# A change to a kernel

A Trainium2 kernel in raw Bass. Each change is traced through the code before it is run; then its result is given, and at the end why.

## The inputs

The reference program's inputs, by name, type and shape:

~~~text
x: float32 [2, 2048, 512]
condB_tauraws: float32 [2]
cond_256: float32 [2, 128]
condB_bn2: float32 [2]
cond_1024: float32 [2, 512]
itok_B_0_30: int32 [2]
itok_B_0_8: int32 [2]
itok_B_0_7: int32 [2]
L0_cond_tau_ctx: float32 []
L0_cond_Wg: float32 [512, 1024]
L0_cond_bg: float32 [512]
L0_cond_Wn1: float32 [128, 512]
L0_cond_bn1: float32 [128]
L0_cond_Wsoma: float32 [512, 512]
L0_cond_bsoma: float32 [512]
L0_cond_Wtemp: float32 [512, 512]
L0_cond_btemp: float32 [512]
L0_cond_Wout: float32 [512, 512]
L0_cond_gamma: float32 [512]
L0_cond_beta: float32 [512]
L1_cond_W: float32 [32, 512, 512]
L1_cond_b: float32 [32, 512]
L2_cond_W1: float32 [10, 512, 128]
L2_cond_b1: float32 [10, 128]
L2_cond_W2: float32 [10, 128, 512]
L2_cond_b2: float32 [10, 512]
L2_cond_gamma: float32 [10, 512]
L2_cond_beta: float32 [10, 512]
L3_cond_weight: float32 [8, 512, 512]
L3_cond_bias: float32 [8, 512]
~~~

## The kernel

This version passes the check below. Parts that the changes do not touch are left out, as marked.

~~~python
from contextlib import ExitStack
import concourse.bass as bass
from concourse import mybir
P = 128
BLK = 512
ALU = mybir.AluOpType
ACT = mybir.ActivationFunctionType
F32 = mybir.dt.float32
F32R = mybir.dt.float32r
I32 = mybir.dt.int32
EPS = 1e-5
def after(engine, semaphore, count):
    if not isinstance(count, int) or count > 0:
        engine.wait_ge(semaphore, count)
def residual_chain_kernel(nc: bass.Bass, t: dict, out: bass.AP):
    B, SEQ, E = t["x"].shape
    NC = E // P
    NBLK = B * SEQ // BLK
    PER_SEQ = SEQ // BLK
    TILES = BLK // P
# ... lines 21 to 26 left out
    x1_tiles = nc.dram_tensor("x1_scratch", (NBLK * TILES, P, E), F32, kind="Internal").ap()
    with ExitStack() as ctx:
        def sb(name, shape, dt=F32):
            return ctx.enter_context(nc.sbuf_tensor(name, shape, dt))
        def sem(name):
            return ctx.enter_context(nc.semaphore(name))
# ... lines 33 to 39 left out
        x_h, x_l = sb("x_h", [P, NC, BLK], F32R), sb("x_l", [P, NC, BLK], F32R)
        x_t = sb("x_t", [P, NC, BLK])
# ... lines 42 to 52 left out
        x_again, normed = stage_a[:, 0:2, :], stage_a[:, 2:4, :]
# ... lines 54 to 67 left out
        keep = sb("keep", [P, NBLK + 1])
        stats = sb("stats", [P, TILES, 6])
# ... lines 70 to 77 stand in the diff
        pt = [ctx.enter_context(nc.psum_tensor(f"pt{i}", [P, 512], F32)) for i in range(2)]
        pc = [ctx.enter_context(nc.psum_tensor(f"pc{i}", [P, 512], F32)) for i in range(2)]
# ... lines 80 to 82 left out
        x1_out = [sem(f"x1_out{s}") for s in range(2)]
# ... lines 84 to 98 left out
        xlo, ctx_scan, ctx_carry, ctx_lo, h1_lo, s_prod, s_lo, gated, prods, traces, tr_carry = (
            sem(n) for n in ("xlo", "ctx_scan", "ctx_carry", "ctx_lo", "h1_lo", "s_prod", "s_lo",
                             "gated", "prods", "traces", "tr_carry"))
        blended, temp_lo, ln_stats, ln_mv, ln_centred, x1_ready = (
            sem(n) for n in ("blended", "temp_lo", "ln_stats", "ln_mv", "ln_centred", "x1_ready"))
        pool_step, ln_rstd = sem("pool_step"), sem("ln_rstd")
# ... lines 105 to 110 left out
        (y_lo, x2_lo, hid_lo, ln2_stats, ln2_mv, x3_sum, x3_lo, out_ready) = (
            sem(n) for n in ("y_lo", "x2_lo", "hid_lo", "ln2_stats", "ln2_mv", "x3_sum", "x3_lo",
                             "out_ready"))
        ln2_rstd = sem("ln2_rstd")
# ... lines 115 to 129 left out
        def tile_of(tiles, i, j):
            return tiles[bass.ds(i * TILES + j, 1)].rearrange("a p e -> (a p) e")
# ... lines 132 to 143 left out
        def w_dest(n, k):
            if n == 0:
                return (w[:, :, :].rearrange("p a b -> p (a b)") for w in (wn1_h, wn1_l))
            h, lo, at = [None, (ws_h, ws_l, 0), (wg_h, wg_l, 0), (wg_h, wg_l, NC), (wt_h, wt_l, 0),
                         (wo_h, wo_l, 0)][n]
            return h[:, at + k, :], lo[:, at + k, :]
        @block.sync
        def _(sp):
            def load_weight(n):
                _, src, raw = L0W[n]
                if n == 3:
                    sp.wait_ge(w_turned, W_BEFORE[2])
                if n in (4, 5):
                    sp.wait_ge(w_turned, W_BEFORE[n])
                sp.dma_start(raw[:, :, :], src).then_inc(weight_in[n], 16)
            def load_x(i, j):
# ... lines 160 to 170 stand in the diff
            load_weight(1)
            load_x(0, 2)
# ... lines 173 to 175 left out
            def step(i, prev, nxt):
                if nxt:
                    load_x(i + 1, 0)
                    load_x(i + 1, 1)
                if prev:
                    j = i - 1
                    load_again(j, 0)
                    load_again(j, 1)
                if nxt:
                    load_x(i + 1, 2)
# ... lines 186 to 193 stand in the diff
            load_x(1, 0)
            load_x(1, 1)
# ... lines 196 to 199 left out
            sp.wait_ge(w_turned, W_BEFORE[5] + W_COUNT[5])
            step(1, True, True)
            with sp.Fori(2, NBLK - 1) as i:
                step(i, True, True)
            step(NBLK - 1, True, False)
            sp.wait_ge(idx_in, 48)
            which = [sp.value_load(idx[0:1, n:n + 1], min_val=0, max_val=m)
# ... lines 207 to 215 left out
            with nc.allow_non_contiguous_dma(reason="bias columns, a few hundred words"):
                for b in range(B):
                    sp.dma_start(seq["b1"][:, b, :], cols_of(t["L1_cond_b"], cat(b))).then_inc(lw_in[b], 16)
                    sp.dma_start(seq["lb1"][:, b, 0:1], cols_of(t["L2_cond_b1"], lang(b))).then_inc(lw_in[b], 16)
                    for n, src in (("b2", "L2_cond_b2"), ("gamma2", "L2_cond_gamma"), ("beta2", "L2_cond_beta")):
                        sp.dma_start(seq[n][:, b, :], cols_of(t[src], lang(b))).then_inc(lw_in[b], 16)
            def load_l1(b):
                if b == 0:
                    sp.wait_ge(temp_lo, NBLK * NC)
                else:
                    sp.wait_ge(v_turned, NC)
                sp.dma_start(stage_b[:, :, :], t["L1_cond_W"][bass.ds(cat(b), 1)].rearrange(
                    "a (k p) o -> p (a k) o", p=P)).then_inc(l1_in[b], 16)
            def load_l2(b):
                sp.wait_ge(v_hi, V_ALL * b + V_L2)
                sp.wait_ge(v_lo, V_ALL * b + V_L2)
                sp.wait_ge(bias_mm, b + 1)
# ... lines 233 to 237 left out
            def load_l3(b):
                sp.wait_ge(v_hi, V_ALL * b + V_L3)
                sp.wait_ge(v_lo, V_ALL * b + V_L3)
                sp.dma_start(stage_b[:, :, :], t["L3_cond_weight"][bass.ds(subj(b), 1)].rearrange(
                    "a (k p) c -> p (a k) c", p=P)).then_inc(l3_in[b], 16)
            def load_b3(b):
                sp.wait_ge(prods, NBLK * NC * D)
                sp.dma_start(mod[:, b, :], t["L3_cond_bias"][bass.ds(subj(b), 1), :].rearrange(
                    "a c -> (a c)").partition_broadcast(P)).then_inc(lw_in[b], 16)
            def load_y(i, j):
                after(sp, ty_done, i * TILES + (j - 1))
                sp.dma_start(x_tok[:, j % 2, :], tile_of(x1_tiles, i, j)).then_inc(y_in[j % 2], 16)
            def store_out(j, k):
                sp.wait_ge(out_ready, j * TILES + k + 1)
                sp.dma_start(tile_of(out_tiles, j, k), ctx_t[:, k % 2, :]).then_inc(out_done[k % 2], 16)
# ... lines 253 to 255 left out
            step(NBLK, True, False)
            load_l2(0)
            load_l3(0)
            for s in range(2):
                sp.wait_ge(x1_out[s], 16 * 2 * NBLK)
            for k in range(TILES):
                load_y(0, k)
            def step2(i, prev, nxt):
                if nxt:
                    load_y(i + 1, 0)
                    load_y(i + 1, 1)
                if prev:
                    store_out(i - 1, 0)
                    store_out(i - 1, 1)
                    store_out(i - 1, 2)
                    store_out(i - 1, 3)
                if nxt:
                    load_y(i + 1, 2)
                    load_y(i + 1, 3)
            step2(0, False, True)
            load_l1(1)
            step2(1, True, True)
            with sp.Fori(2, PER_SEQ) as i:
                step2(i, True, True)
# ... lines 280 to 282 left out
            with sp.Fori(PER_SEQ + 1, NBLK - 1) as i:
# ... lines 284 to 286 left out
            for s in range(2):
                sp.wait_ge(out_done[s], 16 * 2 * NBLK)
        @block.gpsimd
        def _(pool):
# ... lines 291 to 305 left out
                pool.dma_start(idx[0:1, 2 * n:2 * n + 2], t[src].rearrange("(a k) -> a k", a=1)).then_inc(idx_in, 16)
            nc.gpsimd.memset(ident[:, :], 0.0).then_inc(pool_step, 1)
# ... lines 308 to 348 stand in the diff
                n = len(pairs)
                for q, (ah, al, bh, bl) in enumerate(pairs):
# ... lines 351 to 359 left out
            def out_cols(m):
                return slice(m * P, (m + 1) * P)
# ... lines 362 to 375 left out
            def turn_x(i, k):
                pe.wait_ge(x_in[k % 2], (i * 2 + (k // 2 + 1)) * 16)
                if k == 0:
# ... lines 379 to 385 stand in the diff
                pe.wait_ge(xlo, i * TILES + TILES)
                product(pt[0][:, :], [(wn1_h[:, c, :], wn1_l[:, c, :], x_h[:, c, :], x_l[:, c, :])
                                      for c in range(NC)]).then_inc(h1_mm, 1)
            def soma_product(i):
                for m in range(NC):
# ... lines 391 to 395 left out
                    product(pc[m % 2][:, :], [(ws_h[:, c, o], ws_l[:, c, o], x_h[:, c, :], x_l[:, c, :])
# ... lines 397 to 417 left out
            def temp_product(j):
                for c in range(NC):
                    pe.wait_ge(temp_hi, j * NC + (c + 1))
                    pe.wait_ge(temp_lo, j * NC + (c + 1))
                    for m in range(NC):
                        if c == 0:
                            after(pe, ln_centred, j * TILES + (m - 3))
                        o = out_cols(m)
                        nc.tensor.matmul(pm[m][:, :], wt_h[:, c, o], t_h[:, c, :], start=(c == 0), stop=False)
                        nc.tensor.matmul(pm[m][:, :], wt_h[:, c, o], t_l[:, c, :], start=False, stop=False)
                        last = nc.tensor.matmul(pm[m][:, :], wt_l[:, c, o], t_h[:, c, :], start=False,
                                                stop=(c == NC - 1))
                        if c == NC - 1:
                            last.then_inc(wt_mm, 1)
            def out_product(j, k):
                if k == 0:
                    pe.wait_ge(gate_t, j * NC + NC)
                    pe.wait_ge(s_hi, j * NC + NC)
                    pe.wait_ge(s_lo, j * NC + NC)
# ... lines 437 to 454 stand in the diff
                turn_x(0, k)
            prepare(1)
# ... lines 457 to 466 left out
            for k in range(TILES):
                turn_x(1, k)
# ... lines 469 to 478 stand in the diff
            def beta_product(b):
                pe.wait_ge(v_eye, 2 * b + 1)
                if b == 0:
                    pe.wait_ge(ln_centred, NBLK * TILES)
                    pe.wait_ge(xlo, NBLK * TILES)
# ... lines 484 to 486 left out
                for m in range(NC):
                    for c in range(NC):
                        last = nc.tensor.matmul(pt[1][:, 2 * m:2 * m + 1], stage_b[:, c, out_cols(m)],
                                                cols["beta0"][:, c:c + 1], start=(c == 0), stop=(c == NC - 1))
                last.then_inc(bias_mm, 1)
            def turn_l3(b):
# ... lines 493 to 499 left out
                for k in range(NC):
                    if k >= 2:
# ... lines 502 to 508 stand in the diff
                    pe.wait_ge(y_lo, i * TILES + (k - 1))
                turn(pt[k % 2], [x_tok[:, k % 2, out_cols(c)] for c in range(NC)]).then_inc(ty_done, 1)
            def l1_product(i, b, m):
# ... lines 512 to 520 left out
                product(pc[m % 2][:, :], [(wh[:, c, o], wl[:, c, o], x_h[:, c, :], x_l[:, c, :])
                                          for c in range(NC)]).then_inc(l1_mm, 1)
            def w1_product(i, b):
                pe.wait_ge(x2_hi, i * NC + NC)
                pe.wait_ge(x2_lo, i * NC + NC)
                wh, wl = w1_w(b)
                product(pc[0][:, :], [(wh[:, c, :], wl[:, c, :], c_h[:, c, :], c_l[:, c, :])
                                      for c in range(NC)]).then_inc(w1_mm, 1)
            def xx_product(i, b, k):
# ... lines 530 to 533 left out
                tok = out_cols(k)
                turn(pm[k], [x_t[:, c, tok] for c in range(NC)], stop=False)
                wh, wl = w2_w(b)
                nc.tensor.matmul(pm[k][:, :], h_h[:, tok], wh, start=False, stop=False, skip_group_check=True)
# ... lines 538 to 545 stand in the diff
                        pe.wait_ge(x3_sum, j * NC + (c - 1))
                    turn(pt[c % 2], [stage_a[:, k, out_cols(c)] for k in range(TILES)]).then_inc(tn_done, 1)
            def l3_product(j, b, k):
                if k == 0:
                    pe.wait_ge(x3_hi, j * NC + NC)
                    pe.wait_ge(x3_lo, j * NC + NC)
                pe.wait_ge(n2_done, j * TILES + (k + 1))
                tok = out_cols(k)
                wh, wl = l3_w(b)
                product(pm[k][:, :], [(t_h[:, c, tok], t_l[:, c, tok], wh[:, c, :], wl[:, c, :])
                                      for c in range(NC)]).then_inc(l3_mm, 1)
            def step2(i, b, bp, prev, nxt):
# ... lines 558 to 577 stand in the diff
            beta_product(0)
            turn_l3(0)
            split_done(V_ALL)
            pe.wait_ge(z_t, NBLK * NC)
            for k in range(TILES):
                turn_y(0, k)
# ... lines 584 to 590 left out
            split_done(2 * V_ALL)
            step2(PER_SEQ, 1, 0, True, True)
# ... lines 593 to 599 stand in the diff
        def _(act):
# ... lines 601 to 606 left out
            def copy_x(i, k):
                tok = slice(k * P, (k + 1) * P)
# ... lines 609 to 612 left out
                src = pt[k % 2][:, :].rearrange("p (c q) -> p c q", c=NC)
                nc.scalar.activation(x_h[:, :, tok], src, ACT.Identity)
                nc.scalar.activation(x_t[:, :, tok], src, ACT.Identity).then_inc(xcopy, 1)
# ... lines 616 to 620 left out
            def hidden(i):
                act.wait_ge(h1_mm, i + 1)
                after(act, h1_lo, i)
                nc.scalar.activation(h1[:, :], pt[0][:, :], ACT.Gelu, bias=col_bn1[:, 0:1]).then_inc(h1_gelu, 1)
# ... lines 625 to 636 left out
            def gates(j):
                gate_tanh(j, 0)
                gate_tanh(j, 1)
                gated_soma_hi(j, 0)
                gate_tanh(j, 2)
                gated_soma_hi(j, 1)
                gate_tanh(j, 3)
                gated_soma_hi(j, 2)
                gated_soma_hi(j, 3)
# ... lines 646 to 671 left out
            def trace_part(i):
# ... lines 673 to 678 left out
                temporal_hi(i, 1)
# ... lines 680 to 697 stand in the diff
            act.wait_ge(consts_v, 1)
# ... lines 699 to 706 left out
            mod_tanh(0)
# ... lines 708 to 713 stand in the diff
            with act.Fori(2, NBLK - 1) as i:
                step(i, True)
            step(NBLK - 1, False)
# ... lines 717 to 721 left out
            def l2_l3_hi(b):
# ... lines 723 to 727 left out
                for k in range(NC):
                    act.wait_ge(v_turned, b * NC + k + 1)
                    nc.scalar.activation(l3_w(b)[0][:, k, :], pt[k % 2][:, :], ACT.Identity).then_inc(v_hi, 1)
            def copy_y(i, k):
                tok = slice(k * P, (k + 1) * P)
                act.wait_ge(ty_done, i * TILES + (k + 1))
                if k == 0:
                    after(act, l1_mm, i * NC)
                nc.scalar.activation(x_h[:, :, tok], pt[k % 2][:, :].rearrange("p (c q) -> p c q", c=NC),
                                     ACT.Identity).then_inc(y_hi, 1)
            def x2_parts(i, b, m):
                act.wait_ge(l1_mm, i * NC + (m + 1))
                after(act, w1_mm, i)
                nc.scalar.activation(c_h[:, m, :], pc[m % 2][:, :], ACT.Identity, bias=seq["b1"][:, b, m:m + 1])
# ... lines 742 to 747 stand in the diff
                                     bias=seq["beta_b2"][:, b, m:m + 1]).then_inc(x2_all, 1)
            def x3_hi_part(j, m):
                after(act, l3_mm, j * TILES)
                act.wait_ge(x3_sum, j * NC + (m + 1))
                nc.scalar.activation(t_h[:, m, :], gate[:, m % 2, :], ACT.Identity).then_inc(x3_hi, 1)
            def relu_part(i, b):
                act.wait_ge(w1_mm, i + 1)
                after(act, hid_lo, i)
                nc.scalar.activation(h1[:, :], pc[0][:, :], ACT.Relu, bias=seq["lb1"][:, b, 0:1]).then_inc(relu_done, 1)
                act.wait_ge(relu_done, i + 1)
# ... lines 758 to 770 stand in the diff
                x2_parts(i, b, 2)
                if prev:
# ... lines 773 to 789 stand in the diff
            for k in range(TILES):
                copy_y(0, k)
            act.wait_ge(bias_done, 1)
            act.wait_ge(s_prod, NBLK * NC)
            act.wait_ge(x1_out[0], 16 * 2 * NBLK)
            act.wait_ge(x1_out[1], 16 * 2 * NBLK)
# ... lines 796 to 809 left out
        def _(dve):
            def f32(ap):
                return ap.bitcast(F32)
            def prepare(n):
                for k in range(W_COUNT[n]):
# ... lines 815 to 817 left out
                    nc.vector.scalar_tensor_tensor(lo, pm[c % 4][:, :], W_SCALE[n], f32(hi), ALU.mult,
                                                   ALU.subtract).then_inc(w_lo, 1)
            def x_lo_part(i, k):
                tok = slice(k * P, (k + 1) * P)
# ... lines 822 to 829 stand in the diff
                after(dve, ctx_carry, i * NC + (c - 3))
                nc.vector.tensor_tensor_scan(ctx_t[:, c % 2, :], alpha[:, 0:1].to_broadcast([P, BLK]), x_t[:, c, :],
                                             carry[:, 0, c:c + 1], ALU.mult, ALU.add).then_inc(ctx_scan, 1)
            def carry_context(i, c):
                dve.wait_ge(ctx_scan, i * NC + (c + 1))
                nc.vector.tensor_scalar(carry[:, 0, c:c + 1], ctx_t[:, c % 2, BLK - 1:BLK],
                                        keep[:, bass.ds(i + 1, 1)], None, ALU.mult).then_inc(ctx_carry, 1)
            def split_context(i, c):
                dve.wait_ge(ctx_hi, i * NC + (c + 1))
                nc.vector.tensor_tensor(c_l[:, c, :], ctx_t[:, c % 2, :], f32(c_h[:, c, :]),
                                        ALU.subtract).then_inc(ctx_lo, 1)
# ... lines 841 to 855 left out
            def hidden_lo(i):
                dve.wait_ge(h1_hi, i + 1)
                after(dve, mod_mm, i * D)
                nc.vector.tensor_tensor(h_l[:, :], h1[:, :], f32(h_h[:, :]), ALU.subtract).then_inc(h1_lo, 1)
            def gate_soma(j, m):
                dve.wait_ge(gate_t, j * NC + (m + 1))
                dve.wait_ge(soma_g, j * NC + (m + 1))
                nc.vector.scalar_tensor_tensor(gate[:, m % 2, :], gate[:, m % 2, :], 1.0, soma[:, m, :],
                                               ALU.add, ALU.mult).then_inc(s_prod, 1)
# ... lines 865 to 869 left out
            def gates(j):
                gate_soma(j, 0)
                gate_soma(j, 1)
                gated_soma_lo(j, 0)
                gate_soma(j, 2)
                gated_soma_lo(j, 1)
                gate_soma(j, 3)
                gated_soma_lo(j, 2)
                gated_soma_lo(j, 3)
# ... lines 879 to 882 left out
            def modulate(i, m):
                dve.wait_ge(gated, i * NC + (m + 1))
                dve.wait_ge(mod_t, i * D + D)
                nc.vector.scalar_tensor_tensor(tr0[:, m % 2, :], mod[:, 0, :], 2.0, tr1[:, m % 2, :],
                                               ALU.add, ALU.mult).then_inc(prods, 1)
                nc.vector.scalar_tensor_tensor(tr1[:, m % 2, :], mod[:, 1, :], 2.0, tr1[:, m % 2, :],
                                               ALU.add, ALU.mult).then_inc(prods, 1)
            def scan_traces(i, m):
                after(dve, tr_carry, (i * NC + (m - 3)) * D)
                for d, tr in enumerate((tr0, tr1)):
                    dve.wait_ge(prods, i * (D * NC) + (m * D + d + 1))
                    nc.vector.tensor_tensor_scan(tr[:, m % 2, :], alpha[:, 1 + d:2 + d].to_broadcast([P, BLK]),
                                                 tr[:, m % 2, :], carry[:, 1 + d, m:m + 1], ALU.mult,
                                                 ALU.add).then_inc(traces, 1)
                for d, tr in enumerate((tr0, tr1)):
                    dve.wait_ge(traces, i * (D * NC) + (m * D + d + 1))
                    nc.vector.tensor_scalar(carry[:, 1 + d, m:m + 1], tr[:, m % 2, BLK - 1:BLK],
                                            keep[:, bass.ds(i + 1, 1)], None, ALU.mult).then_inc(tr_carry, 1)
            def blend_traces(i, m):
                dve.wait_ge(weighed, i * NC + (m + 1))
                nc.vector.scalar_tensor_tensor(tr0[:, m % 2, :], tr1[:, m % 2, :], w_blend[:, 1, m:m + 1],
                                               tr0[:, m % 2, :], ALU.mult, ALU.add).then_inc(blended, 1)
            def temporal_lo(i, m):
                after(dve, wt_mm, i * NC)
                dve.wait_ge(temp_hi, i * NC + (m + 1))
                nc.vector.tensor_tensor(t_l[:, m, :], tr0[:, m % 2, :], f32(t_h[:, m, :]),
                                        ALU.subtract).then_inc(temp_lo, 1)
            def trace_part(i):
                gate_x(i, 0)
                modulate(i, 0)
                scan_traces(i, 0)
                gate_x(i, 1)
                blend_traces(i, 0)
                modulate(i, 1)
                temporal_lo(i, 0)
                scan_traces(i, 1)
                gate_x(i, 2)
                blend_traces(i, 1)
                modulate(i, 2)
                temporal_lo(i, 1)
# ... lines 923 to 933 stand in the diff
                nc.vector.bn_stats(stats[:, k, :], pm[k][:, :]).then_inc(ln_stats, 1)
                dve.wait_ge(ln_stats, j * TILES + (k + 1))
# ... lines 936 to 964 stand in the diff
            for b in range(B + 1):
                nc.vector.memset(keep[:, b * PER_SEQ:b * PER_SEQ + 1], 0.0).then_inc(setup_v, 1)
            dve.wait_ge(small_in, 16 * 12)
            for d in range(D):
                nc.vector.tensor_tensor(dblend[:, d, :], blend[:, d, :], blend[:, 1 - d, :],
                                        ALU.subtract).then_inc(setup_v, 1)
            nc.vector.tensor_scalar(cols["bg"][:, :], cols["bg"][:, :], 0.5, None, ALU.mult).then_inc(setup_v, 1)
            nc.vector.tensor_scalar(cols["btemp"][:, :], cols["btemp"][:, :], 0.5, None, ALU.mult).then_inc(setup_v, 1)
            nc.vector.tensor_scalar(col_bn2[:, :], col_bn2[:, :], 0.5, None, ALU.mult).then_inc(consts_v, 1)
            prepare(0)
            for k in range(TILES):
                x_lo_part(0, k)
            dve.wait_ge(consts_a, 2)
            nc.vector.tensor_scalar(alpha[:, :], alpha[:, :], 0.5, 0.5, ALU.mult, ALU.add).then_inc(setup_v, 1)
            nc.vector.tensor_scalar(w_blend[:, :, :], w_blend[:, :, :], 0.125, 0.125, ALU.mult,
                                    ALU.add).then_inc(setup_v, 1)
            dve.wait_ge(setup_v, 7 + B + D)
            dve.wait_ge(setup_done, 1)
            for d in range(D):
                nc.vector.tensor_scalar(wn2_h[:, d, :], ident[:, :], 0.0, col_wn2[:, d:d + 1], ALU.mult,
                                        ALU.add).then_inc(setup_v, 1)
            dve.wait_ge(setup_v, 7 + B + 2 * D)
            for d in range(D):
                nc.vector.tensor_scalar(wn2_l[:, d, :], f32(wn2_h[:, d, :]), -1.0, col_wn2[:, d:d + 1], ALU.mult,
                                        ALU.add).then_inc(consts_v, 1)
# ... lines 990 to 993 left out
            context(0)
# ... lines 995 to 1000 stand in the diff
            with dve.Fori(2, NBLK - 1) as i:
                step(i, True)
            step(NBLK - 1, False)
            def add_eye(semaphore, count, b):
                dve.wait_ge(semaphore, count)
                for q in range(NC):
                    o = slice(q * P, (q + 1) * P)
                    last = nc.vector.tensor_tensor(stage_b[:, q, o], stage_b[:, q, o], ident[:, :], ALU.add)
                last.then_inc(v_eye, 1)
            def l1_lo(b):
                for k in range(NC):
                    dve.wait_ge(v_hi, V_ALL * b + k + 1)
                    wh, wl = l1_w(b)
                    nc.vector.tensor_tensor(wl[:, k, :], stage_b[:, k, :], f32(wh[:, k, :]),
                                            ALU.subtract).then_inc(v_lo, 1)
            def biases(b):
# ... lines 1017 to 1019 left out
                nc.vector.tensor_tensor(seq["b1"][:, b, :], share, seq["b1"][:, b, :], ALU.add).then_inc(setup_v, 1)
                dve.wait_ge(setup_v, 7 + B + 2 * D + b + 1)
                nc.vector.tensor_tensor(seq["b1b2"][:, b, :], seq["b1"][:, b, :], seq["b2"][:, b, :], ALU.add)
                nc.vector.tensor_tensor(seq["beta_b2"][:, b, :], seq["beta2"][:, b, :], seq["b2"][:, b, :],
                                        ALU.subtract).then_inc(bias_done, 1)
            def l2_l3_lo(b):
                at = V_ALL * b + V_L2
                dve.wait_ge(v_hi, at + 1)
                wh, wl = w1_w(b)
                nc.vector.tensor_tensor(wl, stage_b[:, 0, :].rearrange("p (k a) -> p k a", k=NC), f32(wh),
                                        ALU.subtract).then_inc(v_lo, 1)
                dve.wait_ge(v_hi, at + 2)
                wh, wl = w2_w(b)
                nc.vector.tensor_tensor(wl, stage_b[:, 1, :], f32(wh), ALU.subtract).then_inc(v_lo, 1)
# ... lines 1034 to 1039 left out
            def y_lo_part(i, k):
                tok = slice(k * P, (k + 1) * P)
                dve.wait_ge(y_hi, i * TILES + (k + 1))
                nc.vector.tensor_tensor(x_l[:, :, tok], pt[k % 2][:, :].rearrange("p (c q) -> p c q", c=NC),
                                        f32(x_h[:, :, tok]), ALU.subtract).then_inc(y_lo, 1)
            def x2_lo_part(i, b, m):
                after(dve, w1_mm, i)
                dve.wait_ge(x2_hi, i * NC + (m + 1))
                nc.vector.scalar_tensor_tensor(c_l[:, m, :], pc[m % 2][:, :], seq["b1"][:, b, m:m + 1],
                                               f32(c_h[:, m, :]), ALU.add, ALU.subtract).then_inc(x2_lo, 1)
            def x3_sum_part(j, b, m):
                dve.wait_ge(tn_done, j * NC + (m + 1))
                dve.wait_ge(x2_all, j * NC + (m + 1))
                if m >= 2:
                    dve.wait_ge(x3_hi, j * NC + (m - 1))
                    dve.wait_ge(x3_lo, j * NC + (m - 1))
                nc.vector.scalar_tensor_tensor(gate[:, m % 2, :], pt[m % 2][:, :], seq["gamma2"][:, b, m:m + 1],
                                               soma[:, m, :], ALU.mult, ALU.add).then_inc(x3_sum, 1)
            def x3_lo_part(j, m):
                after(dve, l3_mm, j * TILES)
                dve.wait_ge(x3_hi, j * NC + (m + 1))
                nc.vector.tensor_tensor(t_l[:, m, :], gate[:, m % 2, :], f32(t_h[:, m, :]),
                                        ALU.subtract).then_inc(x3_lo, 1)
            def hid_lo_part(i):
                dve.wait_ge(hid_hi, i + 1)
                nc.vector.tensor_tensor(h_l[:, :], h1[:, :], f32(h_h[:, :]), ALU.subtract).then_inc(hid_lo, 1)
            def output(j, b, k):
                dve.wait_ge(l3_mm, j * TILES + (k + 1))
                after(dve, out_done[k % 2], (j * 2 + k // 2) * 16)
                nc.vector.tensor_tensor(ctx_t[:, k % 2, :], pm[k][:, :], mod[:, b, :], ALU.add).then_inc(out_ready, 1)
            def norm2_stats(i, k):
                dve.wait_ge(xx_mm, i * TILES + (k + 1))
                nc.vector.bn_stats(stats[:, k, :], pm[k][:, :]).then_inc(ln2_stats, 1)
                dve.wait_ge(ln2_stats, i * TILES + (k + 1))
                dve.sem_inc(stats_seen, 1)
# ... lines 1075 to 1113 stand in the diff
                y_lo_part(0, k)
            step2(0, 0, None, False, True)
# ... lines 1116 to 1126 left out
            x3_sum_part(NBLK - 1, 1, 0)
            x3_sum_part(NBLK - 1, 1, 1)
            x3_lo_part(NBLK - 1, 0)
            x3_sum_part(NBLK - 1, 1, 2)
# ... lines 1131 to 1159 left out
~~~

## The check

Each version is built for the chip and then run in the instruction-level simulator with its race detector on. The run must end, and the outputs must be finite and agree with the reference within bounds. A version can fail by a data race, a semaphore race, a deadlock, NaN or inf, wrong values, a read of memory that it has not written, or a refusal by the build. The simulator fills memory that was never written with NaN and refuses most reads of bytes that still belong to an earlier tile.

## Change 1, to the kernel above

~~~diff
--- before.py
+++ after.py
@@ -70,8 +70,8 @@
         mv = sb("mv", [P, TILES, 2])
         rstd = sb("rstd", [P, TILES])
         nbias = sb("nbias", [P, TILES])
-        newton = sb("newton", [P, 4])
-        const = sb("const", [P, 4])
+        newton = sb("newton", [P, 3, TILES])
+        const = sb("const", [P, 4, TILES])
         l2names = ["b1", "lb1", "b2", "gamma2", "beta2", "b1b2", "beta_b2"]
         seq = {n: sb("seq_" + n, [P, B, NC]) for n in l2names}
         idx = sb("idx", [1, 8], I32)
@@ -160,11 +160,11 @@
                 after(sp, tx_done, i * TILES + (j - 1))
                 sp.dma_start(x_tok[:, j % 2, :], tile_of(x_tiles, i, j)).then_inc(x_in[j % 2], 16)
             def load_again(j, k):
-                after(sp, x1_ready, j * TILES + (k - 1))
+                after(sp, x1_out[k % 2], (j * 2 + k // 2) * 16)
                 sp.dma_start(x_again[:, k % 2, :], tile_of(x_tiles, j, k)).then_inc(again_in[k % 2], 16)
             def store_x1(j, k):
                 sp.wait_ge(x1_ready, j * TILES + k + 1)
-                sp.dma_start(tile_of(x1_tiles, j, k), normed[:, k % 2, :]).then_inc(x1_out[k % 2], 16)
+                sp.dma_start(tile_of(x1_tiles, j, k), x_again[:, k % 2, :]).then_inc(x1_out[k % 2], 16)
             load_x(0, 0)
             load_x(0, 1)
             load_weight(0)
@@ -186,8 +186,8 @@
                     load_x(i + 1, 3)
                 if prev:
                     store_x1(j, 0)
+                    store_x1(j, 1)
                     load_again(j, 2)
-                    store_x1(j, 1)
                     load_again(j, 3)
                     store_x1(j, 2)
                     store_x1(j, 3)
@@ -308,41 +308,42 @@
             pool.wait_ge(pool_step, 1)
             nc.gpsimd.affine_select(out=ident[:, :], in_=ident[:, :], compare_op=ALU.not_equal, fill=1.0,
                                     base=0, pattern=[[-1, P]], channel_multiplier=1).then_inc(setup_done, 1)
-            var_eps, power, corr = newton[:, 0:1], newton[:, 1:2], newton[:, 2:3]
-            eps, minus_half, minus_three, half = (const[:, q:q + 1] for q in range(4))
+            eps, minus_half, minus_three, half = (const[:, q, :] for q in range(4))
             for c, value in ((eps, EPS), (minus_half, -0.5), (minus_three, -3.0), (half, 0.5)):
                 nc.gpsimd.memset(c, value).then_inc(pool_step, 1)
             pool.wait_ge(pool_step, 5)
-            def inv_sqrt(k, at):
-                nc.gpsimd.tensor_tensor(var_eps, mv[:, k, 1:2], eps, ALU.add).then_inc(pool_step, 1)
+            def inv_sqrt(tiles, at):
+                n = tiles.stop - tiles.start
+                v, y, q = newton[:, 0, 0:n], newton[:, 1, 0:n], newton[:, 2, 0:n]
+                nc.gpsimd.tensor_tensor(v, mv[:, tiles, 1], eps[:, 0:n], ALU.add).then_inc(pool_step, 1)
                 pool.wait_ge(pool_step, at + 1)
-                nc.gpsimd.tensor_tensor(power, var_eps, minus_half, ALU.pow).then_inc(pool_step, 1)
+                nc.gpsimd.tensor_tensor(y, v, minus_half[:, 0:n], ALU.pow).then_inc(pool_step, 1)
                 pool.wait_ge(pool_step, at + 2)
-                nc.gpsimd.tensor_tensor(corr, power, power, ALU.mult).then_inc(pool_step, 1)
+                nc.gpsimd.tensor_tensor(q, y, y, ALU.mult).then_inc(pool_step, 1)
                 pool.wait_ge(pool_step, at + 3)
-                nc.gpsimd.tensor_tensor(corr, corr, var_eps, ALU.mult).then_inc(pool_step, 1)
+                nc.gpsimd.tensor_tensor(q, q, v, ALU.mult).then_inc(pool_step, 1)
                 pool.wait_ge(pool_step, at + 4)
-                nc.gpsimd.tensor_tensor(corr, corr, minus_three, ALU.add).then_inc(pool_step, 1)
+                nc.gpsimd.tensor_tensor(q, q, minus_three[:, 0:n], ALU.add).then_inc(pool_step, 1)
                 pool.wait_ge(pool_step, at + 5)
-                nc.gpsimd.tensor_tensor(corr, corr, power, ALU.mult).then_inc(pool_step, 1)
+                nc.gpsimd.tensor_tensor(q, q, y, ALU.mult).then_inc(pool_step, 1)
                 pool.wait_ge(pool_step, at + 6)
+                return q
             with pool.Fori(0, NBLK) as j:
                 for k in range(TILES):
                     pool.wait_ge(ln_mv, j * TILES + (k + 1))
-                    inv_sqrt(k, j * (TILES * 6) + (5 + k * 6))
-                    nc.gpsimd.tensor_tensor(rstd[:, k:k + 1], corr, minus_half, ALU.mult).then_inc(ln_rstd, 1)
+                    corr = inv_sqrt(slice(k, k + 1), j * (TILES * 6) + (5 + k * 6))
+                    nc.gpsimd.tensor_tensor(rstd[:, k:k + 1], corr, minus_half[:, 0:1], ALU.mult).then_inc(ln_rstd, 1)
                     pool.wait_ge(ln_rstd, j * TILES + (k + 1))
             second = 5 + NBLK * TILES * 6
             with pool.Fori(0, NBLK) as j:
-                for k in range(TILES):
-                    at = j * (TILES * 8) + (second + k * 8)
-                    pool.wait_ge(ln2_mv, j * TILES + (k + 1))
-                    inv_sqrt(k, at)
-                    nc.gpsimd.tensor_tensor(rstd[:, k:k + 1], corr, minus_half, ALU.mult).then_inc(pool_step, 1)
-                    nc.gpsimd.tensor_tensor(nbias[:, k:k + 1], corr, mv[:, k, 0:1], ALU.mult).then_inc(pool_step, 1)
-                    pool.wait_ge(pool_step, at + 8)
-                    nc.gpsimd.tensor_tensor(nbias[:, k:k + 1], nbias[:, k:k + 1], half, ALU.mult).then_inc(ln2_rstd, 1)
-                    pool.wait_ge(ln2_rstd, j * TILES + (k + 1))
+                at = j * 8 + second
+                pool.wait_ge(ln2_mv, j * TILES + TILES)
+                corr = inv_sqrt(slice(0, TILES), at)
+                nc.gpsimd.tensor_tensor(rstd[:, :], corr, minus_half, ALU.mult).then_inc(pool_step, 1)
+                nc.gpsimd.tensor_tensor(nbias[:, :], corr, mv[:, :, 0], ALU.mult).then_inc(pool_step, 1)
+                pool.wait_ge(pool_step, at + 8)
+                nc.gpsimd.tensor_tensor(nbias[:, :], nbias[:, :], half, ALU.mult).then_inc(ln2_rstd, 1)
+                pool.wait_ge(ln2_rstd, j + 1)
         @block.tensor
         def _(pe):
             def product(acc, pairs):
@@ -379,7 +380,6 @@
                     after(pe, h1_gelu, i)
                 if k >= 2:
                     pe.wait_ge(xcopy, i * TILES + (k - 1))
-                    pe.wait_ge(xlo, i * TILES + (k - 1))
                 turn(pt[k % 2], [x_tok[:, k % 2, out_cols(c)] for c in range(NC)]).then_inc(tx_done, 1)
             def h1_product(i):
                 pe.wait_ge(xcopy, i * TILES + TILES)
@@ -437,18 +437,16 @@
                 tok = out_cols(k)
                 product(pm[k][:, :], [(s_h[:, c, tok], s_l[:, c, tok], wo_h[:, c, :], wo_l[:, c, :])
                                       for c in range(NC)]).then_inc(wo_mm, 1)
-            def step(i, first, nxt):
+            def step(i, nxt):
+                temp_product(i - 1)
                 h1_product(i)
-                if not first:
-                    temp_product(i - 1)
                 soma_product(i)
                 mod_product(i)
                 z_product(i)
                 for k in range(TILES):
+                    out_product(i - 1, k)
                     if nxt:
                         turn_x(i + 1, k)
-                    if not first:
-                        out_product(i - 1, k)
             pe.wait_ge(setup_done, 1)
             prepare(0)
             for k in range(TILES):
@@ -469,10 +467,10 @@
             prepare(4)
             prepare(5)
             ready(5)
-            step(1, False, True)
+            step(1, True)
             with pe.Fori(2, NBLK - 1) as i:
-                step(i, False, True)
-            step(NBLK - 1, False, False)
+                step(i, True)
+            step(NBLK - 1, False)
             temp_product(NBLK - 1)
             for k in range(TILES):
                 out_product(NBLK - 1, k)
@@ -502,7 +500,9 @@
                         pe.wait_ge(v_hi, V_ALL * b + V_L3 + (k - 1))
                         pe.wait_ge(v_lo, V_ALL * b + V_L3 + (k - 1))
                     turn(pt[k % 2], [stage_b[:, q, out_cols(k)] for q in range(4)]).then_inc(v_turned, 1)
-            def turn_y(i, k):
+            def turn_y(i, k, shared=False):
+                if k < 2 and shared:
+                    pe.wait_ge(x3_sum, i * NC + (k - 5))
                 pe.wait_ge(y_in[k % 2], (i * 2 + (k // 2 + 1)) * 16)
                 if k >= 2:
                     pe.wait_ge(y_hi, i * TILES + (k - 1))
@@ -538,8 +538,8 @@
                 nc.tensor.matmul(pm[k][:, :], h_l[:, tok], wh, start=False, stop=False, skip_group_check=True)
                 nc.tensor.matmul(pm[k][:, :], h_h[:, tok], wl, start=False, stop=True,
                                  skip_group_check=True).then_inc(xx_mm, 1)
-            def turn_n2(j):
-                for c in range(NC):
+            def turn_n2(j, chunks):
+                for c in chunks:
                     if c == 0:
                         pe.wait_ge(n2_done, j * TILES + TILES)
                     if c >= 2:
@@ -558,20 +558,20 @@
                 l1_product(i, b, 0)
                 l1_product(i, b, 1)
                 if prev:
-                    turn_n2(i - 1)
+                    turn_n2(i - 1, (0, 1))
                 l1_product(i, b, 2)
+                if prev:
+                    turn_n2(i - 1, (2, 3))
                 l1_product(i, b, 3)
-                if prev:
-                    l3_product(i - 1, bp, 0)
-                w1_product(i, b)
-                if prev:
-                    for k in range(1, TILES):
+                for k in range(TILES):
+                    if nxt:
+                        turn_y(i + 1, k, prev)
+                    if prev:
                         l3_product(i - 1, bp, k)
+                    if k == 0:
+                        w1_product(i, b)
                 for k in range(TILES):
                     xx_product(i, b, k)
-                if nxt:
-                    for k in range(TILES):
-                        turn_y(i + 1, k)
             def split_done(count):
                 pe.wait_ge(v_hi, count)
                 pe.wait_ge(v_lo, count)
@@ -593,7 +593,7 @@
             with pe.Fori(PER_SEQ + 1, NBLK - 1) as i:
                 step2(i, 1, 1, True, True)
             step2(NBLK - 1, 1, 1, True, False)
-            turn_n2(NBLK - 1)
+            turn_n2(NBLK - 1, range(NC))
             for k in range(TILES):
                 l3_product(NBLK - 1, 1, k)
         @block.scalar
@@ -680,18 +680,20 @@
                 weigh(i, 2)
                 z_tanh(i, 3)
                 temporal_hi(i, 2)
+            def trace_end(i):
                 weigh(i, 3)
                 temporal_hi(i, 3)
             def step(i, nxt):
                 context(i)
+                gates(i - 1)
                 hidden(i)
-                gates(i - 1)
                 soma_gelu(i)
                 mod_tanh(i)
                 trace_part(i)
                 if nxt:
                     for k in range(TILES):
                         copy_x(i + 1, k)
+                trace_end(i)
             prepare(0)
             for k in range(TILES):
                 copy_x(0, k)
@@ -708,6 +710,7 @@
             trace_part(0)
             for k in range(TILES):
                 copy_x(1, k)
+            trace_end(0)
             prepare(4)
             prepare(5)
             step(1, True)
@@ -742,6 +745,7 @@
                 after(act, xx_mm, i * TILES)
                 nc.scalar.activation(x_t[:, m, :], pc[m % 2][:, :], ACT.Identity,
                                      bias=seq["b1b2"][:, b, m:m + 1]).then_inc(x2_hi, 1)
+            def x2_beta(i, b, m):
                 after(act, x3_sum, i * NC + (m - 3))
                 act.wait_ge(x2_hi, i * NC + (m + 1))
                 nc.scalar.activation(soma[:, m, :], x_t[:, m, :], ACT.Identity,
@@ -758,13 +762,15 @@
                 after(act, xx_mm, i * TILES)
                 nc.scalar.activation(h_h[:, :], h1[:, :], ACT.Identity).then_inc(hid_hi, 1)
             def normalise(i, k):
-                act.wait_ge(ln2_rstd, i * TILES + (k + 1))
+                act.wait_ge(ln2_rstd, i + 1)
                 after(act, tn_done, i * NC)
                 nc.scalar.activation(stage_a[:, k, :], pm[k][:, :], ACT.Identity, bias=nbias[:, k:k + 1],
                                      scale=rstd[:, k:k + 1]).then_inc(n2_done, 1)
             def step2(i, b, prev, nxt):
                 x2_parts(i, b, 0)
                 x2_parts(i, b, 1)
+                x2_beta(i, b, 0)
+                x2_beta(i, b, 1)
                 if prev:
                     x3_hi_part(i - 1, 0)
                     x3_hi_part(i - 1, 1)
@@ -773,17 +779,16 @@
                     x3_hi_part(i - 1, 2)
                     x3_hi_part(i - 1, 3)
                 x2_parts(i, b, 3)
-                relu_part(i, b)
-                normalise(i, 0)
-                if nxt:
-                    copy_y(i + 1, 0)
-                    copy_y(i + 1, 1)
-                normalise(i, 1)
-                if nxt:
-                    copy_y(i + 1, 2)
-                    copy_y(i + 1, 3)
-                normalise(i, 2)
-                normalise(i, 3)
+                for k in range(TILES):
+                    if nxt:
+                        copy_y(i + 1, k)
+                    if k == 0:
+                        relu_part(i, b)
+                    if k == 1:
+                        x2_beta(i, b, 2)
+                        x2_beta(i, b, 3)
+                for k in range(TILES):
+                    normalise(i, k)
             l1_hi(0)
             gates(NBLK - 1)
             l2_l3_hi(0)
@@ -822,8 +827,8 @@
                 dve.wait_ge(xcopy, i * TILES + (k + 1))
                 if k == 0:
                     after(dve, z_mm, i * NC)
-                nc.vector.tensor_tensor(x_l[:, :, tok], pt[k % 2][:, :].rearrange("p (c q) -> p c q", c=NC),
-                                        f32(x_h[:, :, tok]), ALU.subtract).then_inc(xlo, 1)
+                nc.vector.tensor_tensor(x_l[:, :, tok], x_t[:, :, tok], f32(x_h[:, :, tok]),
+                                        ALU.subtract).then_inc(xlo, 1)
             def scan_context(i, c):
                 after(dve, ctx_hi, i * NC + (c - 1))
                 after(dve, ctx_lo, i * NC + (c - 1))
@@ -923,11 +928,7 @@
                 scan_traces(i, 2)
                 gate_x(i, 3)
                 blend_traces(i, 2)
-                modulate(i, 3)
                 temporal_lo(i, 2)
-                scan_traces(i, 3)
-                blend_traces(i, 3)
-                temporal_lo(i, 3)
             def norm_stats(j, k):
                 dve.wait_ge(wo_mm, j * TILES + (k + 1))
                 after(dve, ln_mv, j * TILES + (k - 3))
@@ -936,29 +937,43 @@
                 dve.sem_inc(stats_seen, 1)
                 nc.vector.bn_aggr(mv[:, k, :], stats[:, k, :]).then_inc(ln_mv, 1)
                 dve.wait_ge(ln_mv, j * TILES + (k + 1))
-                after(dve, x1_out[k % 2], (j * 2 + k // 2) * 16)
+                after(dve, x1_ready, j * TILES + (k - 1))
                 nc.vector.scalar_tensor_tensor(normed[:, k % 2, :], pm[k][:, :], mv[:, k, 0:1], gamma_row[:, :],
                                                ALU.subtract, ALU.mult).then_inc(ln_centred, 1)
             def norm_sum(j, k):
                 dve.wait_ge(ln_centred, j * TILES + (k + 1))
                 dve.wait_ge(ln_rstd, j * TILES + (k + 1))
                 dve.wait_ge(again_in[k % 2], (j * 2 + (k // 2 + 1)) * 16)
-                nc.vector.scalar_tensor_tensor(normed[:, k % 2, :], normed[:, k % 2, :], rstd[:, k:k + 1],
+                nc.vector.scalar_tensor_tensor(x_again[:, k % 2, :], normed[:, k % 2, :], rstd[:, k:k + 1],
                                                x_again[:, k % 2, :], ALU.mult, ALU.add).then_inc(x1_ready, 1)
-            def norms(j, nxt):
-                for k in range(TILES):
-                    if nxt:
-                        x_lo_part(j + 2, k)
-                    norm_stats(j, k)
-                    if k:
-                        norm_sum(j, k - 1)
-                norm_sum(j, TILES - 1)
+            def tail(i, nxt):
+                j = i - 1
+                norm_stats(j, 0)
+                if nxt:
+                    x_lo_part(i + 1, 0)
+                norm_stats(j, 1)
+                norm_sum(j, 0)
+                if nxt:
+                    x_lo_part(i + 1, 1)
+                norm_stats(j, 2)
+                norm_sum(j, 1)
+                if nxt:
+                    x_lo_part(i + 1, 2)
+                norm_stats(j, 3)
+                modulate(i, 3)
+                scan_traces(i, 3)
+                if nxt:
+                    x_lo_part(i + 1, 3)
+                norm_sum(j, 2)
+                blend_traces(i, 3)
+                norm_sum(j, 3)
+                temporal_lo(i, 3)
             def step(i, nxt):
                 context(i)
+                gates(i - 1)
                 hidden_lo(i)
-                gates(i - 1)
                 trace_part(i)
-                norms(i - 1, nxt)
+                tail(i, nxt)
             nc.vector.memset(keep[:, :], 1.0).then_inc(setup_v, 1)
             nc.vector.memset(carry[:, :, :], 0.0).then_inc(setup_v, 1)
             dve.wait_ge(setup_v, 2)
@@ -995,6 +1010,10 @@
             trace_part(0)
             for k in range(TILES):
                 x_lo_part(1, k)
+            modulate(0, 3)
+            scan_traces(0, 3)
+            blend_traces(0, 3)
+            temporal_lo(0, 3)
             prepare(4)
             prepare(5)
             step(1, True)
@@ -1075,39 +1094,36 @@
                 nc.vector.bn_aggr(mv[:, k, :], stats[:, k, :]).then_inc(ln2_mv, 1)
             def step2(i, b, bp, prev, nxt):
                 x2_lo_part(i, b, 0)
+                x2_lo_part(i, b, 1)
                 if prev:
                     x3_sum_part(i - 1, bp, 0)
-                x2_lo_part(i, b, 1)
-                if prev:
                     x3_sum_part(i - 1, bp, 1)
                     x3_lo_part(i - 1, 0)
-                    x3_sum_part(i - 1, bp, 2)
                     x3_lo_part(i - 1, 1)
                 x2_lo_part(i, b, 2)
                 if prev:
+                    x3_sum_part(i - 1, bp, 2)
                     x3_sum_part(i - 1, bp, 3)
                     x3_lo_part(i - 1, 2)
                     x3_lo_part(i - 1, 3)
                 x2_lo_part(i, b, 3)
-                if prev:
-                    output(i - 1, bp, 0)
-                hid_lo_part(i)
-                if prev:
-                    for k in range(1, TILES):
+                for k in range(TILES):
+                    if nxt:
+                        y_lo_part(i + 1, k)
+                    if prev:
                         output(i - 1, bp, k)
-                norm2_stats(i, 0)
-                norm2_stats(i, 1)
-                norm2_stats(i, 2)
-                if nxt:
-                    y_lo_part(i + 1, 0)
-                norm2_stats(i, 3)
-                if nxt:
-                    for k in range(1, TILES):
-                        y_lo_part(i + 1, k)
+                    if k == 0:
+                        hid_lo_part(i)
+                for k in range(TILES):
+                    norm2_stats(i, k)
             add_eye(l1_in[0], 16, 0)
             l1_lo(0)
             gates(NBLK - 1)
-            norms(NBLK - 1, False)
+            for k in range(TILES):
+                norm_stats(NBLK - 1, k)
+                if k:
+                    norm_sum(NBLK - 1, k - 1)
+            norm_sum(NBLK - 1, TILES - 1)
             biases(0)
             l2_l3_lo(0)
             for k in range(TILES):
~~~

### Trace

1. Hunks in order.
 - `newton`, `const` grow to [P,3,TILES] and [P,4,TILES].
 - SP: `load_again` waits `x1_out` instead of `x1_ready`; `store_x1` reads `x_again`; the two middle SP lines swap.
 - Pool: `inv_sqrt(tiles, at)` takes a slice; the second loop does four tiles at once, and `ln2_rstd` counts once per block.
 - PE: the `xlo` wait leaves `turn_x`; `temp_product(i-1)` goes first in `step`; `out_product` goes before `turn_x`.
 - PE phase 2: `turn_y(..., shared)` waits `x3_sum`; `turn_n2` is split; `turn_y(i+1,k)` moves in front of `l3_product(i-1,k)`.
 - ACT: `trace_end` follows `copy_x`; `gates` precedes `hidden`; `x2_beta` is split off; `copy_y` moves ahead of `normalise`.
 - DVE: `x_lo_part` reads `x_t`; `norm_sum` writes `x_again`; `tail` replaces `norms`; `y_lo_part(i+1,k)` precedes `output(i-1,k)`.

2. Pool counts. One memset and four constant memsets give 5. The first loop adds 6 per tile, 24 per block, matching `j * (TILES * 6) + (5 + k * 6)`. The second adds 6 + 2 = 8 per block, matching `at = j * 8 + second` and the wait for `at + 8`. Operands are [P,n] SBUF views: `mv[:, tiles, 1]` for one tile is [P,1]; `mv[:, :, 0]` is [P,4] at step 2. Pool touches no PSUM, as the Trainium skill requires of that engine. The value `-0.5*q` is the rstd and `0.5*q*mean` its negative times the mean. The counts close.

3. Can Pool overwrite `rstd` for block j+1 while ACT still reads block j? Pool waits `ln2_mv` (j+1)*4+4, which needs `xx_mm` of block j+1. PE issues that after `l3_product(j,k)`, which waits `n2_done` j*4+k+1. ACT has read `rstd` and `nbias` by then. The same chain protects `mv`, since ACT waited `ln2_rstd` before `n2_done`.

4. `x_again` in place. For j=0: `load_again(0,2)` waits `x1_out[0]` 16, which is `store_x1(0,0)` finished. For j=1, k=0 it waits 32, both slot-0 stores of block 0. `store_x1(j,k)` waits `x1_ready` j*4+k+1. No two stores on one `x1_out` sem are in flight: the store of tile 2 follows `norm_sum(j,2)`, which needs `again_in[0]` from a load issued only after the previous store landed. The skill's DMA page requires the full increment, and 16 multiples are what is waited for.

5. `normed` slots. `norm_stats(j,2)` waits `x1_ready` j*4+1, meaning `norm_sum(j,0)`, which precedes it in `tail`. `norm_stats(j,3)` waits j*4+2, and `norm_sum(j,1)` precedes. For k=0 the count is j*4-1, already issued. No self-wait arises. In the final DVE loop, `norm_sum(…,0)` also precedes `norm_stats(…,2)`.

6. Does the new `x_t` read in `x_lo_part(i,k)` race with `copy_x(i+1,k)`? PE waits `xlo` i*4+4 in `h1_product(i)` before it issues `turn_x(i+1,k)`, and `copy_x` follows `tx_done` (that wait falls in lines 609 to 612, left out, but the phase needs turned data). Removing `xlo` from `turn_x` is consistent: only ACT now reads `pt` there, and `xcopy` i*4+(k-1) covers it.

7. Phase 1 cycle hunt, middle step i. PE starts with `temp_product(i-1)`, needing `temp_hi` and `temp_lo` i*4. ACT gives them in `trace_end(i-1)`, after `copy_x(i,3)`; DVE at the end of `tail(i-1)`. Those need `turn_x(i,3)` and `out_product(i-2,3)`, both in PE step i-1. SP step i issues `load_x(i+1,2)` before any store, waiting `tx_done` 4(i+1)+1, that is `turn_x(i+1,0)`. `load_x(i+1,3)` likewise precedes the stores. `store_x1(j,1)` needs `norm_sum(j,1)`, whose predecessors include `norm_stats(j,2)`, hence PE `turn_x(i+1,1)`; its load went out first. `gates(i-1)` needs `wt_mm`, now produced first on PE. No cycle in the printed lines.

8. PSUM `pt` in phase 2. `turn_y(i+1,0)` waits `x3_sum` (i+1)*4-5 = 4i-1, chunk 2 of block i-1 in `pt[0]` read. For k=1 it waits 4i, chunk 3. `x_h` overwriting is held by `l1_mm` (i+1)*4 in `copy_y`. The bank handover is counted correctly.

9. ACT `x2_beta(i,0)` waits `x3_sum` 4i-3 before `x3_hi_part(i-1,0)`. DVE `x3_sum_part(i-1,·,0)` and `(…,1)` carry no `x3_hi` wait for m<2, and `x2_all` for i-1 was posted in the previous step. No cycle here.

10. `turn_y` against the loads. Who supplies tiles 2 and 3 of block i+1, and when? SP `step2` is not in the diff. It issues `load_y(i+1,0)` and `load_y(i+1,1)`, then `store_out(i-1,0)` to `store_out(i-1,3)`, then `load_y(i+1,2)` and `load_y(i+1,3)`. Each store first does `sp.wait_ge(out_ready, j * TILES + k + 1)`.
 At i=0, `prev` is false, so the loads of block 1 all go out and nothing blocks.
 At i=1, SP runs `step2(1, True, True)`. It has issued block 0 and block 1 (four increments on `y_in[0]`, 64) plus `load_y(2,0)`, giving 80. It then needs `out_ready` 1, 2, 3, 4.

11. PE at i=1 runs `turn_y(2,0)`, `l3_product(0,·,0)`, `w1_product`, `turn_y(2,1)`, `l3_product(0,·,1)`, then `turn_y(2,2)`. That one executes `pe.wait_ge(y_in[k % 2], (i * 2 + (k // 2 + 1)) * 16)` with i=2, k=2: (4+2)*16 = 96. Only 80 can arrive. The missing 16 come from `load_y(2,2)`, behind `store_out(0,3)`. Even `store_out(0,2)` needs `out_ready` 3, from `output(0,·,2)`, which waits `l3_mm` 3. `l3_product(0,·,2)` sits behind the blocked `turn_y(2,2)` on PE.

12. Is there an escape? `y_in` is incremented only by `load_y` on SP in the printed code; `out_ready` only by `output`; `l3_mm` only by `l3_product`. DVE is independently parked too: `y_lo_part(i+1,2)` stands before `output(i-1,bp,2)` and waits `y_hi` from ACT `copy_y(2,2)`, needing `turn_y(2,2)`. The old order ran all `l3_product(i-1,k)` before `turn_y`, so the stores could drain. PE's own step for i=1 is in left-out lines 584 to 590, but the printed `step2(PER_SEQ, 1, 0, True, True)` and the later Fori have the same flags and order, so the cycle does not rest on that one call.

13. Weighing. Phase 1 closes on counts, with left-out waits, such as those in `copy_x` and the products, as soft spots for a race. The cycle SP `store_out(i-1,2)` → DVE `output(i-1,2)` → PE `l3_product(i-1,2)` → PE `turn_y(i+1,2)` → SP `load_y(i+1,2)` → SP `store_out(i-1,2)` holds on every schedule. The forecast is a hang in the second phase, at its second block.

Verdict before the run: it deadlocks (chance of passing: 3 in 100).

### Result

The version deadlocked.

~~~text
DeadlockException: Deadlock detected!
simulate(): machine quiescent with 9 timeline(s) still parked — deadlock:
  Core 0: ACT waits for PE, PE waits for SP, SP waits for DVE, DVE waits for ACT.
  The program has branches, so an instruction said to be still to come may never run.
  Core 0: ACT is stuck at I-4283 (Activation, kernel.py:739): ty_done (Sem167) is 10 and must be >= 11. PE I-2578 (Matmult, kernel.py:358) would add 1, but comes 4 instructions after I-2574, where PE is stuck; 13 more instructions would add to it.
  Core 0: PE is stuck at I-2574 (EventSemaphore, just before kernel.py:358): y_in0 (Sem163) is 80 and must be >= 96. SP I-383 (DMACopy, kernel.py:249) would add 16, but comes 2 instructions after I-379, where SP is stuck; 6 more instructions would add to it.
  Core 0: SP is stuck at I-379 (DMACopy, kernel.py:252): out_ready (Sem187) is 2 and must be >= 3. DVE I-5783 (TensorTensor, kernel.py:1088) would add 1, but comes 2 instructions after I-5780, where DVE is stuck; 21 more instructions would add to it.
  Core 0: DVE is stuck at I-5780 (TensorTensor, kernel.py:1062): y_hi (Sem173) is 10 and must be >= 11. ACT I-4283 (Activation, kernel.py:739) would add 1, but ACT is stuck at it; 13 more instructions would add to it.
  Core 0: PL is stuck at I-758 (TensorTensor, kernel.py:318): ln2_mv (Sem184) is 4 and must be
~~~

## Trying a fix

Step 11 found this fault, with step 12: PE lacks `y_in0` 96 (has 80), SP holds `load_y(2,2)` behind `out_ready` 3 (has 2), and DVE and ACT await `y_hi` 11 and `ty_done` 11 (both 10). Issuing all four loads before the stores breaks it in every block.

~~~diff
--- before.py
+++ after.py
@@ -265,4 +265,6 @@
                     load_y(i + 1, 0)
                     load_y(i + 1, 1)
+                    load_y(i + 1, 2)
+                    load_y(i + 1, 3)
                 if prev:
                     store_out(i - 1, 0)
@@ -270,7 +272,4 @@
                     store_out(i - 1, 2)
                     store_out(i - 1, 3)
-                if nxt:
-                    load_y(i + 1, 2)
-                    load_y(i + 1, 3)
             step2(0, False, True)
             load_l1(1)
~~~

`load_y(i+1,2)` and `load_y(i+1,3)` need only `turn_y(i+1,0)` and `turn_y(i+1,1)`. Before the latter PE runs `l3_product(i-1,·,0)` and `w1_product`; neither needs a store of block i-1. `output(i-1,·,2)` still gets its slot from `store_out(i-1,0)`. Counts, and the reuse waits of `x_tok`, are unchanged. The remaining risk is a race or a wrong order in the reordered second phase that the hang hid, likely through a left-out wait; the printed waits show none. Chance of passing: 86 in 100.

The patched version passed the check.

The pass confirms that the second phase now ends, with no race found and outputs within bounds; the patched version was not run on a chip. The patch cures the ring: only the order of SP's requests changed, and the new order of PE, ACT and DVE stays. It adds one ordering: `store_out(i - 1, 0)` now stands behind `load_y(i + 1, 3)`, which waits for `turn_y(i + 1, 1)`.

## Why change 1 failed

An engine's stream is in order, so a wait at its head holds back everything behind it; this comes from the code's streams and waits. Before the change, PE and DVE finished block i-1 before they turned to block i+1, so the stores could drain. A chip would hang too (not run): the Trainium skill's page on debugging hangs names unsatisfiable semaphore waits as a cause.

The trace in hindsight. Steps 10 and 11 decided it, and both hold. Step 12 adds the DVE and ACT links, which are the ones the message reports; the ring in step 13, through `l3_product(i-1,2)`, holds as well.

The passing run settles, for the simulator, the doubts of steps 6 and 7, which rested partly on left-out waits. Step 12 inferred PE's call for i=1 from later calls; the failing run's stall, after two turns of block 2 and two outputs of block 0, agrees with that order.

To carry over. When consumers are reordered so that the next block's work interleaves with the previous block's, replay the untouched DMA queue in its own order: check that no load the consumer needs stands behind a store whose data that consumer yields only later.
